# Spectral image tokenizer, causal attention, product-key memory and second attention

A Trainium2 kernel in raw Bass, and a series of changes to it. Each change is traced through the code, then its result is given.

The kernel walks `G` = 8 groups of `GB` = 4 images. For each group a spectral tokenizer of `L` = 4 layers yields token features, a strictly causal attention follows, and product-key scores are ranked so that the Pool queue can gather table rows into a `ring` of `RING` = 4 slots. The blocks are software-pipelined: `group(g, g_last)` on the tensor engine runs the first attention of group `g` together with the second attention of group `g - 2`. Matmul results go through the eight PSUM banks of `ps`, which `BANKS` assigns by step in the two attentions, and the scalar and vector engines copy them out. Ordering is by hand-counted semaphores: `reached` turns a step name and a turn into a count, and `Steps` orders dependent vector instructions.

## The inputs

The reference program's inputs, by name, type and shape:

~~~text
x: float32 [32, 64, 64, 1]
L0_tok_p_w: float32 [32, 3]
L0_tok_p_b: float32 [32]
L0_tok_fw: float32 [4, 2, 32, 32, 12, 12, 2]
L0_tok_w1_w: float32 [4, 32, 32]
L0_tok_w1_b: float32 [4, 32]
L0_tok_w2_w: float32 [4, 32, 32]
L0_tok_w2_b: float32 [4, 32]
L0_tok_q1_w: float32 [4, 32]
L0_tok_q1_b: float32 [4]
L0_tok_q2_w: float32 [1, 4]
L0_tok_q2_b: float32 [1]
L0_attn_Wq: float32 [64, 512]
L0_attn_bq: float32 [512]
L0_attn_Wk: float32 [64, 512]
L0_attn_bk: float32 [512]
L0_attn_Wv: float32 [64, 512]
L0_attn_bv: float32 [512]
L0_attn_Wu: float32 [512, 64]
L0_attn_bu: float32 [64]
L0_ffn_Wq_pk: float32 [64, 512]
L0_ffn_pk_keys: float32 [2, 64, 8, 32]
L0_ffn_Wq: float32 [64, 512]
L0_ffn_keys_table: float32 [32768, 64]
L0_ffn_values_table: float32 [32768, 64]
L0_ffn_Wo: float32 [512, 64]
~~~

## The kernel

This version passes the check below. Parts that the changes do not touch are left out, as marked.

~~~python
from contextlib import ExitStack
import numpy as np
import concourse.bass as bass
from concourse import mybir
ALU = mybir.AluOpType
ACT = mybir.ActivationFunctionType
AX = mybir.AxisListType
F32 = mybir.dt.float32
U32 = mybir.dt.uint32
P = 128
B, S = 32, 64
C = 32
L = 4
M1 = 12
GB = 4
G = B // GB
HE = 8
K = 16
NK = 64
NKV = NK * NK
MID = 4
J = M1 * M1
XP = S // 2
BANK = 512
PAIRS = [(a, K // (a + 1)) for a in range(K)]
NC = sum(n for _, n in PAIRS)
RING = 4
PIECES = 2 * HE
FY, FX = 2 * 2 * M1, 3 * 2 * M1
PAD = 96
CODE = 64
CODE_AT = 7
ROUND = 2.0 ** 23
BIG = 1e30
LOWEST = -3e38
EPS = 1e-5
def shape_constants():
# ... lines 38 to 73 left out
    strict = np.tile(np.where(j >= i, -BIG, 0.0), (2, 1))
    causal = np.tile(np.where(j > i, -BIG, 0.0), (2, 1))
    rows = np.tile((np.arange(S) > 0) * 1.0, 2)[:, None]
# ... lines 77 to 79 left out
    code = np.tile(((np.arange(HE)[:, None] * float(NKV) + 1) * CODE + first[None] + CODE_AT).reshape(1, HE * K), (P, 1))
    first = np.tile(first * 1.0, (P, 1))
    iota = np.tile(np.arange(K) - float(CODE_AT), (P, 1))
# ... lines 83 to 89 left out
CONST_AT, CONST = shape_constants()
PE_STEPS = ["mid", "image", "h1", "x1", "x2", "qpk", "sims0", "sims1"]
ACT_STEPS = ["mid", "sd1", "x1", "sd2", "x2", "qpk", "sims0", "sims1"]
DVE_STEPS = ["image", "h1", "var1", "xn1", "h2", "var2", "xn2"]
ATT_PE = [["q0", "q1", "q2", "q3", "k0", "k1", "k2", "k3", "v0", "v1", "scores", "pT0", "pT1", "o", "y"],
          ["q0", "q1", "q2", "q3", "k0", "k1", "k2", "k3", "scores", "pT0", "pT1", "o", "y"]]
ATT_ACT = [["q0", "q1", "q2", "q3", "v0", "v1", "exp", "pT", "oT"], ["q0", "q1", "q2", "q3", "exp", "pT", "oT"]]
ATT_DVE = [["k0", "k1", "k2", "k3", "shifted", "prob", "pT", "oT"], ["k0", "k1", "k2", "k3", "shifted", "prob"]]
BANKS = [dict(q=(2, 3, 4, 5), k=(6, 7, 2, 3), v=(4, 5), scores=6, pT=6, o=0, y=5),
         dict(q=(4, 5, 6, 7), k=(2, 3, 4, 5), scores=0, pT=0, o=2, y=4)]
def wait_apart(eng, sem, value, turns):
    eng.wait_ge(sem, value)
    if not isinstance(value, int):
        eng.sem_inc(turns, 1)
def reached(eng, sem, steps, name, turn, apart_from=None):
    value = turn * len(steps) + steps.index(name) + 1
    if apart_from is None:
        eng.wait_ge(sem, value)
    else:
        wait_apart(eng, sem, value, apart_from)
def strided(t, start, dims, rows=(0, P)):
    pitch = 1
    for n in t.shape[1:]:
        pitch *= n
    return bass.AP(tensor=t, offset=start + rows[0] * pitch,
                   ap=[[pitch, rows[1] - rows[0]]] + [[a, b] for a, b in dims])
BY_ACT = [0, 1, 2, 3, 11, 12, 13, 14]
DVE_SEQ = 19
RANK_SEQ = 58
LAST_SEQ = 5
class Steps:
    def __init__(self, sem, per, turn):
        self.sem, self.per, self.turn, self.n = sem, per, turn, 0
    def add(self, ins):
        ins.then_inc(self.sem, 1)
        self.n += 1
    def so_far(self, eng):
        eng.wait_ge(self.sem, self.turn * self.per + self.n)
    def so_far_apart(self, eng, turns):
        wait_apart(eng, self.sem, self.turn * self.per + self.n, turns)
    def close(self):
        assert self.n == self.per, (self.sem, self.n)
def build(nc, x, const, w2s, w1s, fw, b1, b2, w2q, q1t, q2c, q2b, wq, wk, wv, wu, bu, wpk, pk, wq2, wo, table, out):
    ctx = ExitStack()
    with ctx:
        def sb(name, n, dt=F32):
            return ctx.enter_context(nc.sbuf_tensor(name, [P, n], dt))
        def sem(name):
            return ctx.enter_context(nc.semaphore(name))
        cst = sb("cst", CONST.shape[1])
        def const_of(name, rows=(0, P)):
            o, n = CONST_AT[name]
            return cst[rows[0]:rows[1], o:o + n]
        ident = const_of("ident")
        w2_all, w1_all = sb("w2_all", L * C), sb("w1_all", L * P)
        w2_now, w1_now, q_now = sb("w2_now", C), sb("w1_now", P), sb("q_now", C)
        q_all = sb("q_all", (L + 1) * C)
        fw_now = sb("fw_now", J * C)
        b1_all, b2_all = sb("b1_all", L * C), sb("b2_all", L * 16)
        q1_s, q2_s, q2b_s, q2blk = sb("q1_s", MID), sb("q2_s", 1), sb("q2b_s", 1), sb("q2blk", 16)
        wq_s, wk_s, wv_s, wpk_s, wq2_s = (sb(n, HE * S) for n in ("wq_s", "wk_s", "wv_s", "wpk_s", "wq2_s"))
        wu_s, wo_s, bu_s = sb("wu_s", 3 * S + PAD), sb("wo_s", 3 * S + PAD), sb("bu_s", S)
        pk_s = sb("pk_s", 4 * 4 * NK)
        img_in = sb("img_in", XP * GB)
        pixT = sb("pixT", XP * P)
        pix = sb("pix", XP * P)
        ux = sb("ux", M1 * P)
        uxT = sb("uxT", M1 * P)
        vk = sb("vk", 3 * 2 * J)
        modes = sb("modes", J * 16)
        mixed = sb("mixed", 576)
        mixT = sb("mixT", M1 * P)
        zx = sb("zx", 16 * P)
        zxT = sb("zxT", 16 * P)
        mid = sb("mid", 2 * BANK)
        hT = sb("hT", GB * S)
        h1, h2, h2p = sb("h1", 2 * S), sb("h2", 2 * S), sb("h2p", 2 * S)
        zero = sb("zero", C)
        stat, mv, rs, xn = sb("stat", 12), sb("mv", 4), sb("rs", 10), sb("xn", 2 * S)
        xT, xT2, xT2p = sb("xT", GB * S), sb("xT2", GB * S), sb("xT2p", GB * S)
        NQ = HE * GB * S
# ... lines 171 to 175 left out
        sc_at = (0, 2 * BANK)
        pT, oT = [ux, sims2], [uxT, oneh]
        vi = sb("vi", 2 * 2 * HE * K)
        iu = sb("iu", 2 * HE * K, U32)
# ... lines 180 to 193 left out
        ps = ctx.enter_context(nc.psum_tensor("ps", [P, 8, BANK], F32))
# ... lines 195 to 218 left out
        top_ready, exp_done, weighed, scaled = sem("top_ready"), sem("exp_done"), sem("weighed"), sem("rows_scaled")
        saved, kv_saved, out_ready, stored = sem("tokens_saved"), sem("kv_saved"), sem("out_ready"), sem("stored")
        cleared = sem("images_cleared")
        N_EARLY, N_LOADS = 6, 11
        def ux_tile(t):
            return (strided(ux, t * 32, [(2, 16), (P, M1), (1, 2)]),
                    strided(ps, (2 + t) * BANK, [(2 * M1, 16), (2, M1), (1, 2)]))
        def vk_tile(t):
            return (strided(vk, t * 6, [(1, 6), (J, 6), (M1, M1)]),
                    strided(ps, (2 + t) * BANK, [(FX, 6), (M1, 6), (1, M1)]))
        def mixed_tile(t):
            return (strided(mixed, t * 24, [(4, 6), (48, 12), (1, 4)]),
                    strided(ps, (6 + t) * BANK, [(48, 6), (4, 12), (1, 4)]))
        def mixT_tile(k):
            r = (0, 4 * M1)
            return (strided(mixT, k * BANK, [(P, 4), (C, GB), (1, C)], r),
                    strided(ps, (2 + k) * BANK, [(C, 4), (P, GB), (1, C)], r))
        def zx_tile(k):
            return (strided(zx, k * 8, [(2, 4), (32, S), (1, 2)]),
                    strided(ps, (5 + k) * BANK, [(P, 4), (2, S), (1, 2)]))
        def pixT_tile(t):
            return (strided(pixT, (t // 2 * 8 + t % 2) * P, [(2 * P, 4), (1, P)]),
                    strided(ps, (6, 7, 2, 3, 4, 5, 6, 7)[t] * BANK, [(P, 4), (1, P)]))
        def oT_tile(i, b2):
            return (strided(oT[i], b2 * S, [(P, 2), (2 * P, 4), (1, S)]),
                    strided(ps, (BANKS[i]["o"] + b2) * BANK, [(4 * S, 2), (S, 4), (1, S)]))
        block = ctx.enter_context(nc.Block())
        @block.sync
        def _(sp):
            loads = [(cst[:, :], const), (w2_all[:, :], w2s), (b2_all[0:2 * C, :], b2), (w2q_s[0:C + 1, 0:(2 * L + 1) * P], w2q),
                     (q1_s[0:C + 1, :], q1t), (q2_s[:, :], q2c), (b1_all[0:1, :], b1), (q2b_s[:, :], q2b),
                     (wq_s[0:S + 1, :], wq), (wk_s[0:S + 1, :], wk), (wv_s[0:S + 1, :], wv), (wpk_s[0:S + 1, :], wpk),
                     (wq2_s[0:S + 1, :], wq2), (wu_s[:, 0:4 * S], wu), (wo_s[:, 0:4 * S], wo), (bu_s[:, :], bu), (pk_s[:, :], pk),
                     (w1_all[:, :], w1s)]
            assert len(loads) == 1 + N_EARLY + N_LOADS
            sp.dma_start(img_in[:, :], x[0]).then_inc(img_sem, 16)
            for i, (dst, src) in enumerate(loads):
                sp.dma_start(dst, src).then_inc(cst_in if i == 0 else early if i <= N_EARLY else loaded, 16)
            def layer_weights(g):
                with sp.Fori(1, L) as l:
                    sp.wait_ge(m_full, (g * L + l) * 2)
                    sp.dma_start(fw_now[:, :], fw[bass.ds(l, 1)].rearrange("a p n -> (a p) n")).then_inc(fw_sem, 16)
            sp.dma_start(fw_now[:, :], fw[0]).then_inc(fw_sem, 16)
            with sp.Fori(1, G) as g:
                layer_weights(g - 1)
# ... lines 264 to 269 left out
        def _(pe):
            def mm(out_, lhsT, rhs, start=True, stop=True, **kw):
                return nc.tensor.matmul(out_, lhsT, rhs, start=start, stop=stop, **kw)
            def turned(out_, in_, rows=P):
                return nc.tensor.transpose(out_, in_, ident[0:rows, 0:rows])
            def pix_tile(c, bank, sem_):
                for i in range(4):
                    xp = 4 * c + i
                    last = turned(ps[:, bank, i * P:(i + 1) * P], pixT[:, xp * P:(xp + 1) * P])
                last.then_inc(sem_, 1)
            def mid_layer(weights, last):
                for c in range(8):
                    q = c % 4
                    ins = mm(ps[32 * q:32 * q + 32, c // 4, :], weights, pix[:, c * BANK:(c + 1) * BANK],
                             start=False, stop=last, skip_group_check=True)
                return ins
# ... lines 286 to 376 left out
            def tokenizer(g):
                pe.wait_ge(img_done, g + 1)
                for c in range(8):
                    q = c % 4
                    mm(ps[32 * q:32 * q + 32, c // 4, 0:16], zero[:, 0:C], zero[:, 0:16], start=True, stop=False,
                       skip_group_check=True)
                with pe.Fori(0, L) as l:
                    layer(g * L + l)
            def queries(i, turn):
                X, W = ((xT, wq_s), (xT2p, wq2_s))[i]
                for t in range(4):
                    for h in (2 * t, 2 * t + 1):
                        ins = mm(ps[0:S, BANKS[i]["q"][t], (h % 2) * 256:(h % 2 + 1) * 256], W[0:S + 1, h * S:(h + 1) * S],
                                 X[0:S + 1, :])
                    ins.then_inc(att[i]["pe"], 1)
# ... lines 392 to 404 left out
            def values(turn):
                for t in range(2):
                    reached(pe, att[0]["act"], ATT_ACT[0], f"q{2 + t}", turn)
                    mm(ps[:, BANKS[0]["v"][t], :], xT[0:S + 1, t * P:(t + 1) * P], wv_s[0:S + 1, :]).then_inc(att[0]["pe"], 1)
            def scores(i, turn):
                reached(pe, att[i]["act"], ATT_ACT[i], "q3", turn)
                reached(pe, att[i]["dve"], ATT_DVE[i], "k3", turn, pe_turns)
                for hp in range(4):
                    for b in range(GB):
                        for h2 in range(2):
                            c = (2 * hp + h2) * GB * S + b * S
                            ins = mm(ps[S * h2:S * h2 + S, BANKS[i]["scores"] + hp // 2,
                                        (hp % 2) * 256 + b * S:(hp % 2) * 256 + (b + 1) * S],
                                     qT[i][:, c:c + S], kT[i][:, c:c + S], skip_group_check=True)
                ins.then_inc(att[i]["pe"], 1)
            def turned_probs(i, turn):
                reached(pe, att[i]["dve"], ATT_DVE[i], "prob", turn)
                for k in range(8):
                    ins = turned(ps[:, BANKS[i]["pT"] + k // 4, (k % 4) * P:(k % 4 + 1) * P],
                                 zxT[:, sc_at[i] + k * P:sc_at[i] + (k + 1) * P])
                    if k % 4 == 3:
                        ins.then_inc(att[i]["pe"], 1)
            def weighted(i, turn):
                if i == 0:
                    reached(pe, att[i]["dve"], ATT_DVE[i], "pT", turn)
                reached(pe, att[i]["act"], ATT_ACT[i], "pT", turn, pe_turns)
                for hp in range(4):
                    for bp in range(2):
                        for h2 in range(2):
                            for b2 in range(2):
                                r = slice(S * b2, S * b2 + S)
                                h = 2 * hp + h2
                                v = vv[r, bp * 512 + h * S:bp * 512 + (h + 1) * S] if i == 0 else \
                                    kv_of[bp][r, h * P + S:(h + 1) * P]
                                ins = mm(ps[S * h2:S * h2 + S, BANKS[i]["o"] + b2, (bp * 4 + hp) * S:(bp * 4 + hp + 1) * S], v,
                                         pT[i][r, (hp * 2 + bp) * P + h2 * S:(hp * 2 + bp) * P + (h2 + 1) * S],
                                         skip_group_check=True)
                ins.then_inc(att[i]["pe"], 1)
            def result(i, turn):
                if i == 0:
                    reached(pe, att[i]["dve"], ATT_DVE[i], "oT", turn)
                reached(pe, att[i]["act"], ATT_ACT[i], "oT", turn)
                W = (wu_s, wo_s)[i]
                for bp in range(2):
                    for hp in range(4):
                        ins = mm(ps[:, BANKS[i]["y"], bp * P:bp * P + PAD], oT[i][:, (hp * 2 + bp) * P:(hp * 2 + bp + 1) * P],
                                 W[:, hp * S:hp * S + PAD], start=(hp == 0), stop=(hp == 3), skip_group_check=True)
                ins.then_inc(att[i]["pe"], 1)
            def stay_awake(bank, n):
                for _ in range(n):
                    mm(ps[:, bank, :], ident, cst[:, 0:BANK])
            def features_down(g, name):
                reached(pe, dve_step, DVE_STEPS, name, g, pe_turns)
                for t in range(2):
                    ins = turned(ps[0:S, 6, t * P:(t + 1) * P], xn[:, t * S:(t + 1) * S])
                ins.then_inc(pe_step, 1)
            def group(g, g_last):
                tokenizer(g)
                pe.wait_ge(r_act, g * 4 * L + 4 * L + 4)
                pe.wait_ge(r_dve, g * 4 * L + 4 * L + 4)
                for c in range(8):
                    if c == 6:
                        pe.wait_ge(l1_act, g * 4 + 1)
                        pe.wait_ge(l1_dve, g * 4 + 1)
                    pix_tile(c, (2, 3, 4, 5, 6, 7, 2, 3)[c], l1_full)
                if g_last is not None:
                    pe.wait_ge(l1_act, g * 4 + 3)
                    pe.wait_ge(l1_dve, g * 4 + 3)
# ... lines 473 to 475 left out
                pe.wait_ge(l1_dve, g * 4 + 4)
                mid_layer(q_all[:, L * C:(L + 1) * C], True).then_inc(pe_step, 1)
                if g_last is not None:
                    pe.wait_ge(kv_saved, g_last + 1)
                    wait_apart(pe, slots, RING + (g_last + 1) * PIECES, pe_turns)
                    keys(1, g_last)
                if g_last is not None:
                    reached(pe, att[1]["act"], ATT_ACT[1], "q2", g_last)
                reached(pe, act_step, ACT_STEPS, "mid", g)
                for i in range(8):
                    ins = mm(ps[:, 6, i * 16:(i + 1) * 16], mid[:, i * P:(i + 1) * P], q2blk[:, :])
                ins.then_inc(pe_step, 1)
                if g_last is not None:
                    scores(1, g_last)
                reached(pe, dve_step, DVE_STEPS, "image", g, pe_turns)
                for t in range(2):
                    ins = turned(ps[:, 7, t * S:(t + 1) * S], hT[0:S, t * P:(t + 1) * P], S)
                ins.then_inc(pe_step, 1)
                stay_awake(2, 3)
                features_down(g, "xn1")
                reached(pe, act_step, ACT_STEPS, "x1", g)
                queries(0, g)
                keys(0, g)
                values(g)
                scores(0, g)
                if g_last is not None:
                    turned_probs(1, g_last)
                    weighted(1, g_last)
                else:
                    stay_awake(2, 7)
                turned_probs(0, g)
                weighted(0, g)
                result(0, g)
                if g_last is not None:
                    result(1, g_last)
                stay_awake(2, 2 if g_last is not None else 4)
                features_down(g, "xn2")
                reached(pe, act_step, ACT_STEPS, "x2", g)
                for c in range(4):
                    ins = mm(ps[:, 2 + c // 2, (c % 2) * 256:(c % 2 + 1) * 256], wpk_s[0:S + 1, c * P:(c + 1) * P], xT2[0:S + 1, :])
                ins.then_inc(pe_step, 1)
                if g_last is not None:
                    pe.wait_ge(out_ready, g_last + 1)
                reached(pe, act_step, ACT_STEPS, "qpk", g)
                for t in range(2):
                    for c in range(4):
                        ins = mm(ps[:, 4 + 2 * t + c // 2, (c % 2) * 256:(c % 2 + 1) * 256],
                                 qpk[:, c * 256 + t * P:c * 256 + (t + 1) * P], pk_s[:, c * 256:(c + 1) * 256])
                    ins.then_inc(pe_step, 1)
                reached(pe, act_step, ACT_STEPS, "sims0", g, pe_turns)
            pe.wait_ge(early, 16 * N_EARLY)
            for s in range(1, L + 1):
                mm(ps[:, 2, s * MID:(s + 1) * MID], w2q_s[0:C + 1, s * P:(s + 1) * P], q1_s[0:C + 1, :],
                   skip_group_check=True)
            for k, s in enumerate([0] + list(range(L + 1, 2 * L + 1))):
                ins = mm(ps[:, 2, 0:MID], w2q_s[0:C + 1, s * P:(s + 1) * P], q1_s[0:C + 1, :],
                         start=(k == 0), stop=(k == L), skip_group_check=True)
            ins.then_inc(qall_pe, 1)
            pe.wait_ge(built, 1)
            pe.wait_ge(loaded, 16 * N_LOADS)
            group(0, None)
            group(1, None)
            with pe.Fori(2, G) as g:
                group(g, g - 2)
            reached(pe, act_step, ACT_STEPS, "sims1", G - 1)
            for turn in (G - 2, G - 1):
                pe.wait_ge(saved, turn + 1)
                if turn == G - 1:
                    pe.wait_ge(out_ready, turn)
                queries(1, turn)
                pe.wait_ge(kv_saved, turn + 1)
# ... lines 547 to 550 left out
                weighted(1, turn)
                result(1, turn)
        @block.scalar
        def _(act):
            def copy(out_, in_, func=ACT.Copy, **kw):
                return nc.scalar.activation(out_, in_, func, **kw)
            def bank(b, n=BANK, rows=(0, P)):
                return ps[rows[0]:rows[1], b, 0:n]
            def layer(g, l, work):
# ... lines 560 to 563 left out
                def pix_tile(c):
                    act.wait_ge(t1_full, n * 8 + c + 1)
                    copy(pix[:, c * BANK:(c + 1) * BANK], bank((6, 7, 5, 6, 7, 4, 6, 7)[c])).then_inc(t1_act, 1)
                for t in range(4):
                    act.wait_ge(a_full, n * 4 + t + 1)
                    copy(*ux_tile(t)).then_inc(a_act, 1)
                pix_tile(0)
                for t in range(3):
                    act.wait_ge(t2_full, n * 3 + t + 1)
                    copy(uxT[:, t * BANK:(t + 1) * BANK], bank(2 + t)).then_inc(t2_act, 1)
                pix_tile(1)
                pix_tile(2)
# ... lines 576 to 589 left out
                for t in (1, 3):
                    act.wait_ge(t3_full, n * 4 + t + 1)
                    copy(zxT[:, t * BANK:(t + 1) * BANK], bank(2 + t)).then_inc(t3_act, 1)
                for t in (0, 2, 4, 6):
                    act.wait_ge(r_full, n * 8 + t + 1)
                    copy(*pixT_tile(t), ACT.Relu).then_inc(r_act, 1)
            def weigh(turn, t):
                if turn is None:
                    return
                act.wait_ge(top_ready, turn * 2 + t + 1)
                nc.scalar.activation(top[:, :], top[:, :], ACT.Exp).then_inc(exp_done, 1)
            def clear_images():
                copy(pixT[:, :], strided(zero, 0, [(0, XP * P)]))
                copy(modes[:, :], strided(zero, 0, [(0, J * 16)])).then_inc(cleared, 1)
            def draw_grid(g):
                act.wait_ge(cleared, g + 1)
                for k in range(3):
                    copy(strided(pixT, k + 1, [(P, XP), (C, GB)]), strided(cst, CONST_AT["grid"][0] + k, [(3, XP), (0, GB)]))
# ... lines 608 to 621 left out
            def weigh_rows(turn, ks):
                if turn is None:
                    return
                for k in ks:
                    slot = k % RING
                    act.wait_ge(weighed, turn * 2 + k // HE + 1)
                    act.wait_ge(gath[slot], (turn * (PIECES // RING) + k // RING + 1) * K * 16)
                    for m in range(K):
                        rows = ring[:, (slot * K + m) * P:(slot * K + m + 1) * P]
                        ins = nc.scalar.activation(rows, rows, ACT.Copy, scale=wts[:, k * K + m:k * K + m + 1])
                    ins.then_inc(scaled, 1)
            def deviation(g, i):
                reached(act, dve_step, DVE_STEPS, f"var{i}", g)
                nc.scalar.activation(rs[:, 0:2], rs[:, 2:4], ACT.Sqrt).then_inc(act_step, 1)
                reached(act, pe_step, PE_STEPS, f"x{i}", g)
                copy((xT, xT2)[i - 1][0:S, :], bank(6, 256, (0, S))).then_inc(act_step, 1)
            def save_keys(turn):
                act.wait_ge(slots, RING + turn * PIECES + HE)
                copy(kvp[:, :], kv[:, 0:HE * P]).then_inc(kv_saved, 1)
            def queries(i, turn, ts=range(4)):
                for t in ts:
                    reached(act, att[i]["pe"], ATT_PE[i], f"q{t}", turn)
                    copy(qT[i][:, t * BANK:(t + 1) * BANK], bank(BANKS[i]["q"][t], BANK, (0, S)),
                         scale=float(S) ** -0.5).then_inc(att[i]["act"], 1)
            def values(turn):
                for t in range(2):
                    reached(act, att[0]["pe"], ATT_PE[0], f"v{t}", turn)
                    copy(vv[:, t * BANK:(t + 1) * BANK], bank(BANKS[0]["v"][t])).then_inc(att[0]["act"], 1)
            def exp(i, turn):
                reached(act, att[i]["dve"], ATT_DVE[i], "shifted", turn)
                s = zxT[:, sc_at[i]:sc_at[i] + 2 * BANK]
                nc.scalar.activation(s, s, ACT.Exp).then_inc(att[i]["act"], 1)
            def turned_probs(i, turn):
                if i == 0:
                    reached(act, att[i]["pe"], ATT_PE[i], "pT0", turn)
                    copy(pT[i][:, 0:BANK], bank(BANKS[i]["pT"])).then_inc(att[i]["act"], 1)
                else:
                    reached(act, att[i]["pe"], ATT_PE[i], "pT1", turn)
                    copy(pT[i][:, 0:2 * BANK], ps[:, BANKS[i]["pT"]:BANKS[i]["pT"] + 2, :].rearrange("p a b -> p (a b)")
                         ).then_inc(att[i]["act"], 1)
            def weighted(i, turn):
                reached(act, att[i]["pe"], ATT_PE[i], "o", turn)
                if i == 1:
                    copy(*oT_tile(i, 1))
                copy(*oT_tile(i, 0)).then_inc(att[i]["act"], 1)
            def group(g, g_rank, g_last):
                tokenizer(g, g_rank, g_last)
                for c in (0, 2, 4, 6):
                    act.wait_ge(l1_full, g * 8 + c + 1)
                    copy(pix[:, c * BANK:(c + 1) * BANK], bank((2, 3, 4, 5, 6, 7, 2, 3)[c])).then_inc(l1_act, 1)
                if g_last is not None:
                    queries(1, g_last, range(3))
                reached(act, pe_step, PE_STEPS, "mid", g)
                copy(mid[:, :], ps[:, 0:2, :].rearrange("p a b -> p (a b)"), ACT.Relu).then_inc(act_step, 1)
                if g_last is not None:
                    queries(1, g_last, [3])
                deviation(g, 1)
                if g_last is not None:
                    exp(1, g_last)
                queries(0, g)
                values(g)
                if g_last is not None:
                    turned_probs(1, g_last)
                exp(0, g)
                if g_last is not None:
                    weighted(1, g_last)
                turned_probs(0, g)
                clear_images()
                weighted(0, g)
                draw_grid(g + 1)
                deviation(g, 2)
                reached(act, pe_step, PE_STEPS, "qpk", g)
                copy(qpk[:, 0:2 * BANK], ps[:, 2:4, :].rearrange("p a b -> p (a b)")).then_inc(act_step, 1)
                for t in range(2):
                    reached(act, pe_step, PE_STEPS, f"sims{t}", g)
                    copy(sims[:, t * 2 * BANK:(t + 1) * 2 * BANK],
                         ps[:, 4 + 2 * t:6 + 2 * t, :].rearrange("p a b -> p (a b)")).then_inc(act_step, 1)
                if g_last is not None:
                    store(g_last)
            def store(turn):
                act.wait_ge(out_ready, turn + 1)
                act.dma_start(out[bass.ds(turn, 1)].rearrange("a t p n -> p (a t) n"),
                              res[:, :].rearrange("p (t n) -> p t n", t=2)).then_inc(stored, 16)
            act.wait_ge(memz, 1)
            clear_images()
            act.wait_ge(cst_in, 16)
            draw_grid(0)
            act.wait_ge(built, 1)
            act.wait_ge(loaded, 16 * N_LOADS)
            group(0, None, None)
            group(1, 0, None)
            with act.Fori(2, G) as g:
                group(g, g - 1, g - 2)
            weigh(G - 1, 0)
            save_keys(G - 2)
            weigh_rows(G - 2, BY_ACT[4:])
            weigh(G - 1, 1)
            for turn in (G - 2, G - 1):
                queries(1, turn)
                exp(1, turn)
                turned_probs(1, turn)
# ... lines 723 to 730 left out
        def _(dve):
            v = nc.vector
            def bank(b, n=BANK, rows=(0, P)):
                return ps[rows[0]:rows[1], b, 0:n]
            def relu(out_, in_):
                return v.tensor_scalar(out_, in_, 0.0, None, ALU.max)
            def piece(k, turn):
                slot = k % RING
                if k in BY_ACT:
                    dve.wait_ge(scaled, turn * len(BY_ACT) + BY_ACT.index(k) + 1)
                else:
                    mine = [i for i in range(PIECES) if i not in BY_ACT]
                    dve.wait_ge(gath[slot], (turn * (PIECES // RING) + k // RING + 1) * K * 16)
                    rows = strided(ring, slot * K * P, [(P, K), (1, P)])
                    v.tensor_tensor(rows, rows, strided(wts, k * K, [(1, K), (0, P)]), ALU.mult).then_inc(piece_seq, 1)
                    dve.wait_ge(piece_seq, turn * len(mine) + mine.index(k) + 1)
                v.tensor_reduce(kv[:, k * P:(k + 1) * P], strided(ring, slot * K * P, [(1, P), (P, K)]), AX.X,
                                ALU.add).then_inc(slots, 1)
            def layer(g, l, work):
# ... lines 750 to 772 left out
                for t in (0, 2):
                    dve.wait_ge(t3_full, n * 4 + t + 1)
                    v.tensor_copy(zxT[:, t * BANK:(t + 1) * BANK], bank(2 + t)).then_inc(t3_dve, 1)
                for t in (1, 3, 5, 7):
                    dve.wait_ge(r_full, n * 8 + t + 1)
                    relu(*pixT_tile(t)).then_inc(r_dve, 1)
            def normalise(h, i, g, seq):
                for t in range(2):
                    seq.add(v.bn_stats(stat[:, 6 * t:6 * t + 6], h[:, t * S:(t + 1) * S]))
                seq.so_far_apart(dve, dve_turns)
                for t in range(2):
                    seq.add(v.bn_aggr(mv[:, 2 * t:2 * t + 2], stat[:, 6 * t:6 * t + 6]))
                seq.so_far(dve)
                var, sd, r, u = rs[:, 2:4], rs[:, 0:2], rs[:, 4:6], rs[:, 6:8]
                v.tensor_scalar(var, strided(mv, 1, [(2, 2)]), EPS, None, ALU.add).then_inc(dve_step, 1)
                reached(dve, act_step, ACT_STEPS, f"sd{i}", g)
                seq.add(v.reciprocal(r, sd))
                seq.so_far(dve)
                seq.add(v.tensor_tensor(u, r, r, ALU.mult))
                seq.so_far(dve)
                seq.add(v.tensor_tensor(u, u, var, ALU.mult))
                seq.so_far(dve)
                seq.add(v.tensor_scalar(u, u, -0.5, 1.5, ALU.mult, ALU.add))
                seq.so_far(dve)
                seq.add(v.tensor_tensor(r, r, u, ALU.mult))
                seq.so_far(dve)
                for t in range(2):
                    ins = v.tensor_scalar(xn[:, t * S:(t + 1) * S], h[:, t * S:(t + 1) * S], mv[:, 2 * t:2 * t + 1],
                                          rs[:, 4 + t:5 + t], ALU.subtract, ALU.mult)
                ins.then_inc(dve_step, 1)
            def keys(i, turn, ts=range(4)):
                for t in ts:
                    reached(dve, att[i]["pe"], ATT_PE[i], f"k{t}", turn)
                    v.tensor_copy(kT[i][:, t * BANK:(t + 1) * BANK], bank(BANKS[i]["k"][t], BANK, (0, S))
                                  ).then_inc(att[i]["dve"], 1)
            def masked(i, turn, seq):
                reached(dve, att[i]["pe"], ATT_PE[i], "scores", turn)
                rows = strided(zxT, sc_at[i], [(S, 16), (1, S)])
                o = CONST_AT[("strict", "causal")[i]][0]
                seq.add(v.tensor_tensor(rows, strided(ps, BANKS[i]["scores"] * BANK, [(S, 16), (1, S)]),
                                        strided(cst, o, [(0, 16), (1, S)]), ALU.add))
                seq.so_far(dve)
                seq.add(v.tensor_reduce(red[:, 48 * i:48 * i + 16], rows, AX.X, ALU.max))
                seq.so_far(dve)
                v.tensor_tensor(rows, rows, strided(red, 48 * i, [(1, 16), (0, S)]), ALU.subtract).then_inc(att[i]["dve"], 1)
            def result(i):
                return strided(ps, BANKS[i]["y"] * BANK, [(P, 2), (1, S)])
            def probabilities(i, turn, seq):
                rows = strided(zxT, sc_at[i], [(S, 16), (1, S)])
                total, inverse = red[:, 48 * i + 16:48 * i + 32], red[:, 48 * i + 32:48 * i + 48]
                reached(dve, att[i]["act"], ATT_ACT[i], "exp", turn)
                seq.add(v.tensor_reduce(total, rows, AX.X, ALU.add))
                seq.so_far(dve)
                seq.add(v.reciprocal(inverse, total))
                seq.so_far(dve)
                if i == 0:
                    seq.add(v.tensor_scalar(inverse, inverse, const_of("rows")[:, 0:1], None, ALU.mult))
                    seq.so_far(dve)
                v.tensor_tensor(rows, rows, strided(red, 48 * i + 32, [(1, 16), (0, S)]), ALU.mult).then_inc(att[i]["dve"], 1)
            def rank(t, g, seq):
# ... lines 833 to 944 left out
            def group(g, g_rank, g_last):
# ... lines 946 to 949 left out
                def ranks(t, count):
                    for _ in range(count):
                        if ranking[t]:
                            next(ranking[t], None)
                def pieces(turn, ks):
                    if turn is not None:
                        for k in ks:
                            if k == 0 and g_last is not None:
                                dve.wait_ge(kv_saved, g_last + 1)
                            piece(k, turn)
# ... lines 960 to 974 left out
                for c in (1, 3, 5, 7):
                    dve.wait_ge(l1_full, g * 8 + c + 1)
                    v.tensor_copy(pix[:, c * BANK:(c + 1) * BANK], bank((2, 3, 4, 5, 6, 7, 2, 3)[c])).then_inc(l1_dve, 1)
                if g_last is not None:
                    keys(1, g_last)
                reached(dve, pe_step, PE_STEPS, "image", g)
# ... lines 981 to 987 left out
                turn_over(g_rank, g_last, seq1)
                reached(dve, pe_step, PE_STEPS, "h1", g)
                v.tensor_copy(h1[:, :], bank(7, 2 * S)).then_inc(dve_step, 1)
                reached(dve, dve_step, DVE_STEPS, "h1", g)
                normalise(h1, 1, g, seq)
                pieces(g_rank, [5])
                if g_last is not None:
                    masked(1, g_last, seq1)
                keys(0, g, range(2))
                if g_last is not None:
                    probabilities(1, g_last, seq1)
                keys(0, g, range(2, 4))
                pieces(g_rank, [6])
                masked(0, g, seq0)
                probabilities(0, g, seq0)
                reached(dve, att[0]["pe"], ATT_PE[0], "pT1", g)
                v.tensor_copy(pT[0][:, BANK:2 * BANK], bank(BANKS[0]["pT"] + 1)).then_inc(att[0]["dve"], 1)
                pieces(g_rank, [7])
                reached(dve, att[0]["pe"], ATT_PE[0], "o", g)
                v.tensor_copy(*oT_tile(0, 1)).then_inc(att[0]["dve"], 1)
                reached(dve, att[0]["pe"], ATT_PE[0], "y", g)
                h3 = h2[:, :].rearrange("p (t s) -> p t s", t=2)
                seq.add(v.tensor_tensor(h3, h1[:, :].rearrange("p (t s) -> p t s", t=2), result(0), ALU.add))
                seq.so_far(dve)
                v.tensor_tensor(h3, h3, strided(bu_s, 0, [(0, 2), (1, S)]), ALU.add).then_inc(dve_step, 1)
                reached(dve, dve_step, DVE_STEPS, "h2", g)
                normalise(h2, 2, g, seq)
                if g_last is not None:
                    finish(g_last, seq1)
                pieces(g_rank, [8, 9, 10])
                seq.close()
            def turn_over(g_rank, g_last, seq):
                if g_last is not None:
                    dve.wait_ge(stored, 16 * g_last + 16)
                    seq.add(v.tensor_copy(res[:, :], h2p[:, :]))
                    seq.so_far(dve)
                if g_rank is not None:
                    reached(dve, dve_step, DVE_STEPS, "h2", g_rank)
                    v.tensor_copy(h2p[:, :], h2[:, :])
                    if g_last is not None:
                        reached(dve, att[1]["pe"], ATT_PE[1], "q3", g_last)
                    v.tensor_copy(xT2p[0:S + 1, :], xT2[0:S + 1, :]).then_inc(saved, 1)
            def finish(turn, seq):
                reached(dve, att[1]["pe"], ATT_PE[1], "y", turn)
                r = res[:, :].rearrange("p (t s) -> p t s", t=2)
                v.tensor_tensor(r, r, result(1), ALU.add).then_inc(out_ready, 1)
                seq.close()
            v.memset(zero[:, :], 0.0).then_inc(memz, 1)
            for z in (q_all, zx, mixT):
                v.memset(z[:, :], 0.0)
            for z in (wu_s, wo_s):
                v.memset(z[:, 4 * S:3 * S + PAD], 0.0)
            for o in (xT, xT2):
                ins = v.memset(o[S:S + 1, :], 1.0)
            ins.then_inc(memz, 1)
            dve.wait_ge(memz, 2)
            v.memset(res[:, :], 0.0).then_inc(stored, 16)
            v.memset(red[:, :], 0.0).then_inc(slots, RING)
            v.memset(top[:, :], 0.0).then_inc(r_act, 4)
            v.memset(den[:, :], 0.0).then_inc(r_dve, 4)
            dve.wait_ge(cst_in, 16)
            dve.wait_ge(early, 16 * N_EARLY)
            v.tensor_scalar(b1_all[0:1, :], b1_all[0:1, :], float(S), None, ALU.mult)
            v.tensor_scalar(b2_all[0:2 * C, :], b2_all[0:2 * C, :], float(S), None, ALU.mult)
# ... lines 1052 to 1056 left out
            ins.then_inc(built, 1)
            dve.wait_ge(loaded, 16 * N_LOADS)
            group(0, None, None)
            group(1, 0, None)
# ... lines 1061 to 1082 left out
        def _(pool):
            with pool.Fori(0, G) as g:
                for k in range(PIECES):
                    if k % HE == 0:
                        pool.wait_ge(idx_ready, g * 2 + k // HE + 1)
                    wait_apart(pool, slots, g * PIECES + k + 1, pool_turns)
                    for m in range(K):
                        o = (k % RING * K + m) * P
                        pool.indirect_dma_start(out=ring[:, o:o + P], out_offset=None, in_=table,
                                                in_offset=bass.IndirectOffsetOnAxis(ap=idx[:, k * K + m:k * K + m + 1], axis=0)
                                                ).then_inc(gath[k % RING], 16)
def kernel(**inputs):
# ... lines 1095 to 1107 left out
    laid["w2s"] = _np.tile(w2s.reshape(C, L * C), (4, 1))
# ... lines 1109 to 1127 left out
    q2[:, :GB * MID] = _np.tile(a["tok_q2_w"].reshape(1, MID), (4, GB))
    laid["q2c"] = q2.reshape(P, 1)
    laid["q2b"] = _np.tile(a["tok_q2_b"].reshape(1, 1), (P, 1))
# ... lines 1131 to 1133 left out
    laid["bu"] = _np.tile(a["attn_bu"][None], (P, 1))
# ... lines 1135 to 1145 left out
    for name, v in laid.items():
        v = _np.ascontiguousarray(v)
        arrays[f"in_{name}"] = v
        args[name] = nc.dram_tensor(f"in_{name}", v.shape, _mybir.dt.from_np(v.dtype), kind="ExternalInput").ap()
    args["out"] = nc.dram_tensor("out_h", (G, 2, P, S), F32, kind="ExternalOutput").ap()
# ... lines 1151 to 1154 left out
~~~

## The check

Each version is built for the chip and then run in the instruction-level simulator with its race detector on. The run must end, and the outputs must be finite and agree with the reference within bounds. A version can fail by a data race (a PSUM bank conflict among them), a semaphore race, a deadlock, NaN or inf, wrong values, a read of memory that it has not written, or a refusal by the build. The simulator fills memory that was never written with NaN and refuses most reads of bytes that still belong to an earlier tile.

## Change 1, to the kernel above

~~~diff
--- before.py
+++ after.py
@@ -148,7 +148,7 @@
         b1_all, b2_all = sb("b1_all", L * C), sb("b2_all", L * 16)
         q1_s, q2_s, q2b_s, q2blk = sb("q1_s", MID), sb("q2_s", 1), sb("q2b_s", 1), sb("q2blk", 16)
         wq_s, wk_s, wv_s, wpk_s, wq2_s = (sb(n, HE * S) for n in ("wq_s", "wk_s", "wv_s", "wpk_s", "wq2_s"))
-        wu_s, wo_s, bu_s = sb("wu_s", 3 * S + PAD), sb("wo_s", 3 * S + PAD), sb("bu_s", S)
+        wu_s, wo_s, bu_s = sb("wu_s", 4 * S), sb("wo_s", 4 * S), sb("bu_s", S)
         pk_s = sb("pk_s", 4 * 4 * NK)
         img_in = sb("img_in", XP * GB)
         pixT = sb("pixT", XP * P)
@@ -248,7 +248,7 @@
             loads = [(cst[:, :], const), (w2_all[:, :], w2s), (b2_all[0:2 * C, :], b2), (w2q_s[0:C + 1, 0:(2 * L + 1) * P], w2q),
                      (q1_s[0:C + 1, :], q1t), (q2_s[:, :], q2c), (b1_all[0:1, :], b1), (q2b_s[:, :], q2b),
                      (wq_s[0:S + 1, :], wq), (wk_s[0:S + 1, :], wk), (wv_s[0:S + 1, :], wv), (wpk_s[0:S + 1, :], wpk),
-                     (wq2_s[0:S + 1, :], wq2), (wu_s[:, 0:4 * S], wu), (wo_s[:, 0:4 * S], wo), (bu_s[:, :], bu), (pk_s[:, :], pk),
+                     (wq2_s[0:S + 1, :], wq2), (wu_s[:, :], wu), (wo_s[:, :], wo), (bu_s[:, :], bu), (pk_s[:, :], pk),
                      (w1_all[:, :], w1s)]
             assert len(loads) == 1 + N_EARLY + N_LOADS
             sp.dma_start(img_in[:, :], x[0]).then_inc(img_sem, 16)
@@ -447,12 +447,9 @@
                 W = (wu_s, wo_s)[i]
                 for bp in range(2):
                     for hp in range(4):
-                        ins = mm(ps[:, BANKS[i]["y"], bp * P:bp * P + PAD], oT[i][:, (hp * 2 + bp) * P:(hp * 2 + bp + 1) * P],
-                                 W[:, hp * S:hp * S + PAD], start=(hp == 0), stop=(hp == 3), skip_group_check=True)
+                        ins = mm(ps[:, BANKS[i]["y"], bp * S:(bp + 1) * S], oT[i][:, (hp * 2 + bp) * P:(hp * 2 + bp + 1) * P],
+                                 W[:, hp * S:(hp + 1) * S], start=(hp == 0), stop=(hp == 3), skip_group_check=True)
                 ins.then_inc(att[i]["pe"], 1)
-            def stay_awake(bank, n):
-                for _ in range(n):
-                    mm(ps[:, bank, :], ident, cst[:, 0:BANK])
             def features_down(g, name):
                 reached(pe, dve_step, DVE_STEPS, name, g, pe_turns)
                 for t in range(2):
@@ -491,7 +488,6 @@
                 for t in range(2):
                     ins = turned(ps[:, 7, t * S:(t + 1) * S], hT[0:S, t * P:(t + 1) * P], S)
                 ins.then_inc(pe_step, 1)
-                stay_awake(2, 3)
                 features_down(g, "xn1")
                 reached(pe, act_step, ACT_STEPS, "x1", g)
                 queries(0, g)
@@ -501,14 +497,11 @@
                 if g_last is not None:
                     turned_probs(1, g_last)
                     weighted(1, g_last)
-                else:
-                    stay_awake(2, 7)
                 turned_probs(0, g)
                 weighted(0, g)
                 result(0, g)
                 if g_last is not None:
                     result(1, g_last)
-                stay_awake(2, 2 if g_last is not None else 4)
                 features_down(g, "xn2")
                 reached(pe, act_step, ACT_STEPS, "x2", g)
                 for c in range(4):
@@ -815,8 +808,6 @@
                 seq.add(v.tensor_reduce(red[:, 48 * i:48 * i + 16], rows, AX.X, ALU.max))
                 seq.so_far(dve)
                 v.tensor_tensor(rows, rows, strided(red, 48 * i, [(1, 16), (0, S)]), ALU.subtract).then_inc(att[i]["dve"], 1)
-            def result(i):
-                return strided(ps, BANKS[i]["y"] * BANK, [(P, 2), (1, S)])
             def probabilities(i, turn, seq):
                 rows = strided(zxT, sc_at[i], [(S, 16), (1, S)])
                 total, inverse = red[:, 48 * i + 16:48 * i + 32], red[:, 48 * i + 32:48 * i + 48]
@@ -1006,9 +997,9 @@
                 reached(dve, att[0]["pe"], ATT_PE[0], "o", g)
                 v.tensor_copy(*oT_tile(0, 1)).then_inc(att[0]["dve"], 1)
                 reached(dve, att[0]["pe"], ATT_PE[0], "y", g)
+                seq.add(v.tensor_tensor(h2[:, :], h1[:, :], bank(BANKS[0]["y"], 2 * S), ALU.add))
+                seq.so_far(dve)
                 h3 = h2[:, :].rearrange("p (t s) -> p t s", t=2)
-                seq.add(v.tensor_tensor(h3, h1[:, :].rearrange("p (t s) -> p t s", t=2), result(0), ALU.add))
-                seq.so_far(dve)
                 v.tensor_tensor(h3, h3, strided(bu_s, 0, [(0, 2), (1, S)]), ALU.add).then_inc(dve_step, 1)
                 reached(dve, dve_step, DVE_STEPS, "h2", g)
                 normalise(h2, 2, g, seq)
@@ -1029,14 +1020,11 @@
                     v.tensor_copy(xT2p[0:S + 1, :], xT2[0:S + 1, :]).then_inc(saved, 1)
             def finish(turn, seq):
                 reached(dve, att[1]["pe"], ATT_PE[1], "y", turn)
-                r = res[:, :].rearrange("p (t s) -> p t s", t=2)
-                v.tensor_tensor(r, r, result(1), ALU.add).then_inc(out_ready, 1)
+                v.tensor_tensor(res[:, :], res[:, :], bank(BANKS[1]["y"], 2 * S), ALU.add).then_inc(out_ready, 1)
                 seq.close()
             v.memset(zero[:, :], 0.0).then_inc(memz, 1)
             for z in (q_all, zx, mixT):
                 v.memset(z[:, :], 0.0)
-            for z in (wu_s, wo_s):
-                v.memset(z[:, 4 * S:3 * S + PAD], 0.0)
             for o in (xT, xT2):
                 ins = v.memset(o[S:S + 1, :], 1.0)
             ins.then_inc(memz, 1)
~~~

The change narrows each output-projection matmul in `result` from `PAD` to `S` columns, packs both halves of bank `y` side by side, shrinks `wu_s` and `wo_s`, and deletes `stay_awake` with its calls. Two things are to be checked: whether the columns of bank `y` that the vector engine adds are those `result` writes, and whether no wait or bank 2 read depends on the `stay_awake` matmuls.

`result` runs `bp` over 0 and 1 and writes `bp * S:(bp + 1) * S`, which is columns 0–63 and 64–127 of bank `y`. The vector engine adds `bank(BANKS[0]["y"], 2 * S)` and `bank(BANKS[1]["y"], 2 * S)`, columns 0–127. The second chain's `start=(hp == 0)` comes after the first chain's `stop`; the Trainium skill's PSUM page says such a start clears written bits over the bank, not data, so the finished half stays. `W[:, hp * S:(hp + 1) * S]` ends at column 256, the new width, all of it loaded. The sum into `h2` is still one `seq.add` followed by `seq.so_far(dve)`.

`stay_awake` issued `mm(ps[:, bank, :], ident, cst[:, 0:BANK])` with no `.then_inc`, and the deleted padding memsets had none, so every count stands. The bank 2 reads for `q0`, `k2`, `oT_tile(1, 0)` and `qpk` each wait for a named tensor-engine step. `queries(0, g)`, `weighted(1, g_last)` and the `wpk_s` matmuls rewrite all 512 columns with `start=True`, so nothing needs the deleted matmuls.

Verdict: it passes the check.

Result: the version passed the check.

## Change 2, to the kernel above

~~~diff
--- before.py
+++ after.py
@@ -508,7 +508,6 @@
                 result(0, g)
                 if g_last is not None:
                     result(1, g_last)
-                stay_awake(2, 2 if g_last is not None else 4)
                 features_down(g, "xn2")
                 reached(pe, act_step, ACT_STEPS, "x2", g)
                 for c in range(4):
~~~

The change removes the `stay_awake` call between the `result` calls and `features_down(g, "xn2")`, leaving the helper and its other calls. Two things are to be checked: whether the `wpk_s` matmuls into banks 2 and 3 are ordered after the scalar reads in `weighted(1, g_last)`, and whether the transposes of `features_down` are ordered by semaphores after the last readers of bank 6.

In `weighted(1, g_last)` the scalar engine copies `oT_tile(i, 1)` from bank 3, then `oT_tile(i, 0)` from bank 2 with the `oT` increment. The tensor engine's `result(1, g_last)` waits for that step, `turn * 7 + 7` on `att[1]["act"]`. The `wpk_s` matmuls stand after it and also wait for `x2`, whose copy is later on the scalar queue, strict FIFO by the Trainium skill's PSUM page. Both reads precede the overwrite. In groups without `g_last`, the key reads of banks 2 and 3 end before `scores(0, g)` passes its `k3` wait. The four matmuls cover both banks afresh, so `qpk` reads nothing of the removed ones.

Bank 6 holds the scores and then the first half of the turned probabilities. The vector read of the scores ends before `prob`, for which `turned_probs(0, g)` waits. The scalar copy of `pT0` increments `pT`, and `weighted(0, g)` waits for it at `turn * 9 + 8`. Both waits precede `features_down(g, "xn2")`, which adds its own wait for `xn2`. The removed call had no `.then_inc`, so every count is unchanged.

Verdict: it passes the check.

Result: the version passed the check.

## Change 3, on top of change 1

~~~diff
--- before.py
+++ after.py
@@ -516,7 +516,7 @@
                                  qpk[:, c * 256 + t * P:c * 256 + (t + 1) * P], pk_s[:, c * 256:(c + 1) * 256])
                     ins.then_inc(pe_step, 1)
                 reached(pe, act_step, ACT_STEPS, "sims0", g, pe_turns)
-            pe.wait_ge(early, 16 * N_EARLY)
+            pe.wait_ge(loaded, 16 * N_EARLY)
             for s in range(1, L + 1):
                 mm(ps[:, 2, s * MID:(s + 1) * MID], w2q_s[0:C + 1, s * P:(s + 1) * P], q1_s[0:C + 1, :],
                    skip_group_check=True)
~~~

The change makes the tensor engine's first wait test `loaded` instead of `early`, still for the value `16 * N_EARLY`. Two things are to be checked: whether `loaded` reaching that value guarantees that `w2q_s` and `q1_s` have landed before the first matmuls read them, and whether that value of `loaded` is a well-defined point while all `N_LOADS` transfers increment it.

In `loads`, entry 0 increments `cst_in`, entries 1 to 6 `early`, and entries 7 to 17 `loaded`. `w2q_s` is entry 3 and `q1_s` entry 4, so both land under `early`. After the edit no tensor-engine wait on `early` stands ahead of the first `mm`, and `pe.wait_ge(built, 1)` comes after these matmuls. The Trainium skill's DMA page says each participating engine posts one increment per transfer. A lagging engine thus withholds at most 11 of the 176 counts, and the other 165 can pass 96 while its share of `w2q_s` is missing. The operands are not guaranteed.

The wait asks `loaded` for `16 * N_EARLY` = 96. The sync engine starts eleven transfers on `loaded` back to back, 176 in all, with no wait between. The counts of `q2b_s` to `wq2_s` can make 96, and so can a mixture with `wu_s`, `wo_s`, `bu_s`, `pk_s` and `w1_all`. The value therefore identifies no set of finished loads: a semaphore race at the wait itself, met before the unordered reads of `w2q_s` and `q1_s` behind it.

Verdict: it fails with a semaphore race.

Result: the version failed with a semaphore race.

~~~text
SemaphoreRace: PE (I-132) waits for semaphore $102 loaded >= 96, which can be met by SP (I-60) (incremented it to 16), SP (I-61) (incremented it to 32), SP (I-62) (incremented it to 48), SP (I-63) (incremented it to 64), SP (I-64) (incremented it to 80), SP (I-65) (incremented it to 96) and also by SP (I-65) (incremented it to 96), SP (I-66) (incremented it to 112), SP (I-67) (incremented it to 128), SP (I-68) (incremented it to 144), SP (I-69) (incremented it to 160), SP (I-70) (incremented it to 176): on hardware the wait may pass after either.
~~~
